# A change to a kernel

A Trainium2 kernel in Tile. Each change is traced through the code before it is run; then its result is given, and at the end why.

## The inputs

From the reference program:

~~~python
kernel_name = 'mk_gnn_resnorm_d2_gnn_r16_25a2c8'
~~~

The reference program's inputs, by name, type and shape:

~~~text
x: float32 [3125, 256]
src: int32 [103125]
dst: int32 [103125]
L0_gnn_Wq: float32 [256, 256]
L0_gnn_bq: float32 [256]
L0_gnn_Wk: float32 [256, 256]
L0_gnn_bk: float32 [256]
L0_gnn_Wv: float32 [256, 256]
L0_gnn_bv: float32 [256]
L0_gnn_Wp: float32 [256, 256]
L0_gnn_bp: float32 [256]
L0_gnn_ln_g: float32 [256]
L0_gnn_ln_b: float32 [256]
L0_gnn_W1: float32 [1024, 256]
L0_gnn_b1: float32 [1024]
L0_gnn_W2: float32 [256, 1024]
L0_gnn_b2: float32 [256]
L1_gnn_W_s: float32 [256, 256]
L1_gnn_W_t: float32 [256, 256]
L1_gnn_W_attn: float32 [1, 256]
L1_gnn_W_fc: float32 [256, 256]
L1_gnn_b_fc: float32 [256]
~~~

## The kernel

This version passes the check below. Parts that the changes do not touch are left out, as marked.

~~~python
import math
from contextlib import ExitStack
import concourse.bass as bass
import concourse.tile as tile
from concourse import mybir
from concourse.bass import ds
from concourse._compat import with_exitstack
F32 = mybir.dt.float32
F32R = mybir.dt.float32r
BF16 = mybir.dt.bfloat16
I32 = mybir.dt.int32
AF = mybir.ActivationFunctionType
OP = mybir.AluOpType
AX = mybir.AxisListType
PSUM = bass.MemoryType.PSUM
DRAM = bass.MemoryType.DRAM
P = 128
NB = 125
H = 8
HD = 32
EPS = 1e-5
CLIP = 10.0
DEN_LO = 1e-25
DEN_HI = 1e30
EMAX = 75.0
def col(ap1d):
    return ap1d.rearrange("(p o) -> p o", o=1)
@with_exitstack
def tile_gnn(ctx: ExitStack, tc: tile.TileContext, x, src, dst,
# ... lines 30 to 32 left out
    N, C = x.shape
    E = src.shape[0]
    FF = W1.shape[0]
    NW = N // NB
    EB = E // NB
    SL = CAP * P
    NS = NW * CAP
    NHI = -(-N // P)
    H3 = 3 * NHI
    KC = C // P
    FC = FF // P
    TW = C + 2
    SW = 2 * C + 2
    QS = 1.0 / math.sqrt(HD)
    SCLIP = CLIP * math.sqrt(HD)
    assert NW * NB == N and EB * NB == E and KC == 2 and CAP % 2 == 0 and SL <= E
    const = ctx.enter_context(tc.tile_pool(name="const", bufs=1))
    dram = ctx.enter_context(tc.tile_pool(name="dram", bufs=1, space=DRAM))
    ctx.enter_context(tc.manual_schedule())
    kv_d = dram.tile([N, 2 * C], F32, name="kv_d")
    drow_d = dram.tile([NW, SL], BF16, name="drow_d")
    lrow_d = dram.tile([NW, SL], BF16, name="lrow_d")
    tab_d = dram.tile([N, SW], F32, name="tab_d")
    t_d = dram.tile([N, 2 * TW], F32, name="t_d")
    xe_d = dram.tile([NW, P, CAP, C], F32, name="xe_d")
    ident = const.tile([P, P], F32, name="ident")
    jp = const.tile([P, P], I32, name="jp")
    nc.gpsimd.iota(jp, pattern=[[1, P]], base=0, channel_multiplier=-1)
    nc.vector.tensor_scalar(ident, jp, 0.0, None, op0=OP.is_equal)
    iota_f = const.tile([P, P], F32, name="iota_f")
    nc.gpsimd.iota(iota_f, pattern=[[1, P]], base=0, channel_multiplier=0,
                   allow_small_or_imprecise_dtypes=True)
    iota_b = const.tile([P, P], BF16, name="iota_b")
    nc.vector.tensor_copy(iota_b, iota_f)
    iota_p = const.tile([P, 1], F32, name="iota_p")
    nc.gpsimd.iota(iota_p, pattern=[[0, 1]], base=0, channel_multiplier=1,
                   allow_small_or_imprecise_dtypes=True)
    wbase = const.tile([P, NW], F32, name="wbase")
    nc.gpsimd.iota(wbase, pattern=[[NB, NW]], base=0, channel_multiplier=0,
                   allow_small_or_imprecise_dtypes=True)
    ones_c = const.tile([P, 1], F32, name="ones_c")
    nc.vector.memset(ones_c, 1.0)
    ones_r = const.tile([1, P], F32, name="ones_r")
    nc.vector.memset(ones_r, 1.0)
    eps_c = const.tile([P, 1], F32, name="eps_c")
    nc.vector.memset(eps_c, EPS)
    WkvT = const.tile([P, KC, 2 * C], F32, name="WkvT")
    WqT = const.tile([P, KC, C], F32, name="WqT")
    WpT = const.tile([P, KC, C], F32, name="WpT")
    W1T = const.tile([P, KC, FF], F32, name="W1T")
    W2T = const.tile([P, FC, C], F32, name="W2T")
    WsT = const.tile([P, KC, C], F32, name="WsT")
    WtT = const.tile([P, KC, TW], F32, name="WtT")
    WfcT = const.tile([P, KC, C], F32, name="WfcT")
    brow = const.tile([1, 4, C], F32, name="brow")
    b1p = const.tile([P, FC], F32, name="b1p")
    wat = const.tile([P, C], F32, name="wat")
    srcI = const.tile([P, NS], I32, name="srcI")
    rel = const.tile([P, NS], F32, name="rel")
    inw = const.tile([P, NS], F32, name="inw")
    flags = const.tile([1, 4], F32, name="flags")
    nc.vector.memset(flags, 0.0)
    def transpose_weight(wn, rows, dst_of, ps_pool, pool):
        R = rows // P
        cols = wn.shape[2]
        for k in range(cols // P):
            for r0 in range(0, R, 4):
                n = min(4, R - r0)
                ps = ps_pool.tile([P, 4, P], F32, name="wtp", bufs=2)
                for r in range(n):
                    nc.tensor.transpose(ps[:, r, :], wn[:, r0 + r, k * P:(k + 1) * P], ident)
                nc.scalar.activation(dst_of(k, r0 * P, n * P),
                                     ps[:, :n, :].rearrange("p r c -> p (r c)"), AF.Copy)
    with tc.tile_pool(name="su", bufs=2) as su, tc.tile_pool(name="sups", bufs=2, space=PSUM) as sups:
        def load_w(W, name):
            rows, cols = W.shape
            t = su.tile([P, rows // P, cols], F32, name=name, bufs=1)
            nc.sync.dma_start(t, W.rearrange("(r p) c -> p r c", p=P))
            return t
        dstI = su.tile([NB, EB], I32, name="dstI", bufs=1)
        nc.sync.dma_start(dstI, dst.rearrange("(p e) -> p e", p=NB))
        wk_n = load_w(Wk, "wk_n")
        wv_n = load_w(Wv, "wv_n")
        xin = su.tile([NB, NW, C], F32, name="xin", bufs=1)
        xv = x.rearrange("(w p) c -> p w c", p=NB)
        w0 = 0
        while w0 < NW:
            w1 = min(NW, w0 + 5)
            nc.sync.dma_start(xin[:, w0:w1, :], xv[:, w0:w1, :])
            w0 = w1
        bkv = su.tile([NB, 2, C], F32, name="bkv", bufs=1)
        nc.scalar.dma_start(bkv[:, 0, :], bk.partition_broadcast(NB))
        nc.scalar.dma_start(bkv[:, 1, :], bv.partition_broadcast(NB))
        for i, b in enumerate((bq, bp, b2, b_fc)):
            nc.scalar.dma_start(brow[:, i, :], b.rearrange("(o c) -> o c", o=1))
        nc.scalar.dma_start(wat, W_attn[0].partition_broadcast(P))
        transpose_weight(wk_n, C, lambda k, l, n: WkvT[:, k, l:l + n], sups, su)
        transpose_weight(wv_n, C, lambda k, l, n: WkvT[:, k, C + l:C + l + n], sups, su)
        dstF = su.tile([NB, EB], F32, name="dstF", bufs=1)
        nc.vector.tensor_copy(dstF, dstI)
        cnt = su.tile([NB, NW], F32, name="cnt", bufs=1)
        nc.vector.memset(cnt, 0.0)
        scr = su.tile([NB, EB], F32, name="scr", bufs=1)
        for w in range(1, NW):
            nc.vector.tensor_scalar(scr, dstF, float(NB * w), 0.0, op0=OP.is_lt, op1=OP.add,
                                    accum_out=cnt[:, w:w + 1])
        pso = sups.tile([1, NW], F32, name="misc", bufs=1)
        nc.tensor.matmul(pso, ones_c[:NB], cnt, start=True, stop=True)
        offI = su.tile([1, NW], I32, name="offI", bufs=1)
        nc.vector.tensor_scalar(offI, pso, float(E - SL), None, op0=OP.min)
        WG = 5
        for g0 in range(0, NW, WG):
            g1 = min(NW, g0 + WG)
            n = g1 - g0
            si = su.tile([CAP, WG, P], I32, name="si")
            di = su.tile([CAP, WG, P], I32, name="di")
# ... lines 149 to 152 left out
            sf = su.tile([CAP, WG, P], F32, name="sf")
            df = su.tile([CAP, WG, P], F32, name="df")
# ... lines 155 to 158 left out
            db = su.tile([CAP, WG, P], BF16, name="db")
            nc.vector.tensor_copy(db[:, :n], df[:, :n])
            nc.sync.dma_start(drow_d[g0:g1].rearrange("w (j p) -> j w p", p=P), db[:, :n])
            lI = su.tile([CAP, WG, P], I32, name="lI")
            nc.vector.tensor_scalar(lI[:, :n], si[:, :n], P - 1, None, op0=OP.bitwise_and)
            lb = su.tile([CAP, WG, P], BF16, name="lb")
            nc.vector.tensor_copy(lb[:, :n], lI[:, :n])
            nc.sync.dma_start(lrow_d[g0:g1].rearrange("w (j p) -> j w p", p=P), lb[:, :n])
            ps = sups.tile([P, 2, WG * CAP], F32, name="idxp", bufs=1)
# ... lines 168 to 173 left out
        for w in range(NW):
            if w % 2 == 0:
                m = min(2, NW - w)
                psx = sups.tile([P, 2, KC, NB], F32, name="psx")
                for i in range(m):
                    for k in range(KC):
                        nc.tensor.transpose(psx[:, i, k, :], xin[:, w + i, k * P:(k + 1) * P],
                                            ident[:NB, :NB])
                xT = su.tile([P, 2, KC, NB], F32, name="xT")
                nc.scalar.activation(xT[:, :m], psx[:, :m], AF.Copy)
            ps = sups.tile([NB, 2 * C], F32, name="pskv")
            for k in range(KC):
                nc.tensor.matmul(ps, xT[:, w % 2, k, :], WkvT[:, k, :], start=(k == 0), stop=(k == KC - 1))
            kvt = su.tile([NB, 2 * C], F32, name="kvt", bufs=3)
            nc.vector.tensor_tensor(kvt, ps, bkv.rearrange("p a c -> p (a c)"), op=OP.add)
            nc.scalar.dma_start(kv_p[:, w, :], kvt)
        nc.vector.tensor_scalar(inw, rel, 0.0, float(NB - 1), op0=OP.max, op1=OP.min)
        nc.vector.tensor_tensor(inw, inw, rel, op=OP.is_equal)
        cov = su.tile([P, 1], F32, name="cov", bufs=1)
        nc.vector.tensor_reduce(cov, inw, AX.X, OP.add)
        psc = sups.tile([1, 1], F32, name="misc", bufs=1)
        nc.tensor.matmul(psc, ones_c, cov, start=True, stop=True)
        nc.vector.tensor_scalar(flags[:, 0:1], psc, float(E), None, op0=OP.not_equal)
        wn = load_w(Wq, "wq_n")
# ... lines 198 to 202 left out
        wn = su.tile([P, KC, FF], F32, name="w2_n", bufs=1)
        nc.sync.dma_start(wn, W2.rearrange("(r p) c -> p r c", p=P))
        transpose_weight(wn, C, lambda k, l, n: W2T[:, k, l:l + n], sups, su)
        wn = load_w(W_s, "ws_n")
# ... lines 207 to 211 left out
        cols = su.tile([P, KC, 3], F32, name="cols", bufs=1)
# ... lines 213 to 215 left out
        b1c = su.tile([P, FC], F32, name="b1c", bufs=1)
        nc.scalar.dma_start(b1c, b1.rearrange("(f p) -> p f", p=P))
        psb = sups.tile([P, FC], F32, name="misc", bufs=1)
        for f in range(FC):
            for k in range(KC):
                nc.tensor.matmul(psb[:, f:f + 1], W1T[:, k, f * P:(f + 1) * P], cols[:, k, 1:2],
                                 start=(k == 0), stop=(k == KC - 1))
        nc.vector.tensor_tensor(b1p, psb, b1c, op=OP.add)
        for k in range(KC):
            nc.vector.tensor_scalar(W1T[:, k, :], W1T[:, k, :], cols[:, k, 0:1], None, op0=OP.mult)
        psu = sups.tile([P, KC], F32, name="misc", bufs=1)
        for k in range(KC):
# ... lines 228 to 230 left out
        nc.vector.memset(WtT[:, :, C:], 0.0)
        nc.vector.tensor_scalar(WtT[:, :, C], psu, 0.2, None, op0=OP.mult)
    def copy_act(o, i):
        nc.scalar.activation(o, i, AF.Copy)
    def layer_norm(pool, xin_, o):
        st = pool.tile([NB, 6], F32, name="lst")
        nc.vector.bn_stats(st, xin_)
        mv = pool.tile([NB, 2], F32, name="lmv")
        nc.vector.bn_aggr(mv, st)
        r = pool.tile([NB, 4], F32, name="lrr")
        nc.scalar.activation(r[:, 0:1], mv[:, 1:2], AF.Ln, bias=eps_c[:NB])
        nc.scalar.activation(r[:, 1:2], r[:, 0:1], AF.Exp, scale=-0.5)
        yield
        nc.vector.tensor_scalar(r[:, 2:3], mv[:, 1:2], EPS, r[:, 1:2], op0=OP.add, op1=OP.mult)
        nc.vector.tensor_scalar(r[:, 2:3], r[:, 2:3], r[:, 1:2], -0.5, op0=OP.mult, op1=OP.mult)
        nc.vector.tensor_scalar(r[:, 3:4], r[:, 2:3], 1.5, r[:, 1:2], op0=OP.add, op1=OP.mult)
        nc.vector.tensor_scalar(o, xin_, mv[:, 0:1], r[:, 3:4], op0=OP.subtract, op1=OP.mult)
        yield
    def transpose_rows(pool, pp, xin_, name):
        ps = pp.tile([P, KC, NB], F32, name="np", bufs=2)
        for k in range(KC):
            nc.tensor.transpose(ps[:, k, :], xin_[:, k * P:(k + 1) * P], ident[:NB, :NB])
        t = pool.tile([P, KC, NB], F32, name=name)
        copy_act(t, ps)
        return t
    def make_q(pool, pp, xw):
        xT = transpose_rows(pool, pp, xw, "qxT")
        yield None
        ps = pp.tile([NB, C], F32, name="np", bufs=2)
        for k in range(KC):
            nc.tensor.matmul(ps, xT[:, k, :], WqT[:, k, :], start=(k == 0), stop=False)
        nc.tensor.matmul(ps, ones_r[:, :NB], brow[:, 0, :], start=False, stop=True)
        q2 = pool.tile([NB, 2, C], F32, name="q2")
        nc.scalar.activation(q2[:, 0, :].bitcast(F32R), ps, AF.Copy)
        nc.vector.tensor_tensor(q2[:, 1, :].bitcast(F32R), ps, q2[:, 0, :], op=OP.subtract)
        yield q2
    def expand(ps, ohT, q2):
        nc.tensor.matmul(ps, ohT.bitcast(F32R), q2[:, 0, :].bitcast(F32R), start=True, stop=False)
        nc.tensor.matmul(ps, ohT.bitcast(F32R), q2[:, 1, :].bitcast(F32R), start=False, stop=True)
    def node_phase(pool, pp, acc, xw, tab_dst, t_dst):
        rd = pool.tile([NB, H], F32, name="rd")
        nc.vector.tensor_scalar(rd, acc[:, C:], 1e-6, None, op0=OP.max)
        nc.vector.reciprocal(rd, rd)
        wvn = pool.tile([NB, C], F32, name="wvn")
        nc.vector.tensor_tensor(wvn.rearrange("p (h d) -> p h d", h=H),
                                acc[:, :C].rearrange("p (h d) -> p h d", h=H),
                                rd[:, :, None].to_broadcast([NB, H, HD]), op=OP.mult)
        yield
        wT = transpose_rows(pool, pp, wvn, "nT")
        yield
        ps = pp.tile([NB, C], F32, name="np", bufs=2)
# ... lines 282 to 284 left out
        xr = pool.tile([NB, C], F32, name="xr")
        nc.vector.tensor_tensor(xr, ps, xw, op=OP.add)
        yield
        xh = pool.tile([NB, C], F32, name="xh")
        yield from layer_norm(pool, xr, xh)
        nc.vector.tensor_tensor(xr, xr, xw, op=OP.add)
        hT = transpose_rows(pool, pp, xh, "nT")
        yield
        g = pool.tile([P, FC, NB], F32, name="gel")
        pss = []
        for f0 in range(0, FC, 4):
            ps = pp.tile([P, 4, P], F32, name="np", bufs=2)
            for f in range(f0, f0 + 4):
# ... lines 298 to 300 left out
                if f % 2:
                    yield
            pss.append(ps)
        for f in range(FC):
            nc.scalar.activation(g[:, f, :], pss[f // 4][:, f % 4, :NB], AF.Gelu, bias=b1p[:, f:f + 1])
        yield
        ps = pp.tile([NB, C], F32, name="np", bufs=2)
        nc.tensor.matmul(ps, ones_r[:, :NB], brow[:, 2, :], start=True, stop=False)
        for f in range(FC):
            nc.tensor.matmul(ps, g[:, f, :], W2T[:, f, :], start=False, stop=(f == FC - 1))
            if f % 2:
                yield
        nc.vector.tensor_tensor(xr, ps, xr, op=OP.add)
        row = pool.tile([NB, SW], F32, name="row")
        yield from layer_norm(pool, xr, row[:, TW:])
        x1T = transpose_rows(pool, pp, row[:, TW:], "nT")
        yield
        pss = pp.tile([NB, C], F32, name="np", bufs=2)
# ... lines 319 to 321 left out
        pst = pp.tile([NB, TW], F32, name="np", bufs=2)
        for k in range(KC):
            nc.tensor.matmul(pst, x1T[:, k, :], WtT[:, k, :], start=(k == 0), stop=(k == KC - 1))
        copy_act(row[:, :C], pss)
        th = pool.tile([NB, 2, TW], F32, name="th")
        nc.scalar.activation(th[:, 0, :].bitcast(F32R), pst, AF.Copy)
        yield
        nc.vector.tensor_tensor(pss, pst[:, :C], row[:, :C], op=OP.add)
        nc.vector.tensor_tensor(th[:, 1, :].bitcast(F32R), pst, th[:, 0, :], op=OP.subtract)
        sl = pool.tile([NB, 1], F32, name="sl")
        nc.vector.scalar_tensor_tensor(wvn, pss, 0.0, wat[:NB], op0=OP.max, op1=OP.mult, accum_out=sl)
        nc.vector.scalar_tensor_tensor(row[:, C:C + 1], sl, -0.8, pst[:, C:C + 1],
                                       op0=OP.mult, op1=OP.subtract)
        nc.vector.memset(row[:, C + 1:C + 2], 0.0)
        nc.sync.dma_start(tab_dst, row)
        nc.sync.dma_start(t_dst, th.rearrange("p a c -> p (a c)"))
        yield
    def final_phase(pool, pp, agg, x1, out_dst):
        ag = pool.tile([NB, C], F32, name="ag")
        copy_act(ag, agg)
        yield
        aT = transpose_rows(pool, pp, ag, "aT")
        yield
        ps = pp.tile([NB, C], F32, name="np", bufs=2)
# ... lines 346 to 348 left out
        y = pool.tile([NB, C], F32, name="y")
        nc.vector.tensor_tensor(y, ps, x1, op=OP.add)
        o = pool.tile([NB, C], F32, name="o")
        yield from layer_norm(pool, y, o)
        nc.sync.dma_start(out_dst, o)
        yield
    def run_all(gen):
        r = None
        for v in gen:
            r = v
        return r
    def gather(o, table, idx):
        nc.gpsimd.indirect_dma_start(out=o, out_offset=None, in_=table,
                                     in_offset=bass.IndirectOffsetOnAxis(ap=idx, axis=0))
    x_w = x.rearrange("(w p) c -> w p c", p=NB)
    out_w = out.rearrange("(w p) c -> w p c", p=NB)
    tab_w = tab_d.rearrange("(w p) c -> w p c", p=NB)
    t_w = t_d.rearrange("(w p) c -> w p c", p=NB)
    PR = CAP // 2
    def fast_l0():
        with tc.tile_pool(name="l0", bufs=2) as pool, \
                tc.tile_pool(name="l0n", bufs=2) as npool, \
                tc.tile_pool(name="l0p", bufs=2, space=PSUM) as pp:
            Q, OT, XW, KVP, WVT, OH, ACC, SC = {}, {}, {}, {}, {}, {}, {}, {}
            NP_ = NW * PR
            def prologue(w):
                XW[w] = npool.tile([NB, C], F32, name="xw", bufs=3)
                nc.sync.dma_start(XW[w], x_w[w])
                rb = pool.tile([NB, SL], BF16, name="rb", bufs=1)
                nc.sync.dma_start(rb, drow_d[w].partition_broadcast(NB))
                yield
                ot = pool.tile([NB, SL], F32, name="ot")
                OT[w] = ot
                n = 4
                st = SL // n
                gq = make_q(npool, pp, XW[w])
                for i in range(n):
                    nc.vector.tensor_scalar(ot[:, i * st:(i + 1) * st].bitcast(F32R),
                                            rb[:, i * st:(i + 1) * st], iota_p[:NB], None,
                                            op0=OP.is_equal)
                    v = next(gq, None)
                    if v is not None:
                        Q[w] = v
                    yield
            def issue_gather(i):
                KVP[i] = pool.tile([P, 2, 2 * C], F32, name="kvp", bufs=5)
                w, j = divmod(i, PR)
                for a in range(2):
                    b = w * CAP + 2 * j + a
                    gather(KVP[i][:, a, :], kv_d[:, :], srcI[:, b:b + 1])
            def score_mm(i):
                w, j = divmod(i, PR)
                ps = pp.tile([P, 2, C], F32, name="qe")
                for a in range(2):
                    b = 2 * j + a
                    expand(ps[:, a, :], OT[w][:, b * P:(b + 1) * P], Q[w])
                SC[i] = ps
            def onehots(i):
                w, j = divmod(i, PR)
                if j % 2 == 0:
                    n = min(4, CAP - 2 * j)
                    ps = pp.tile([P, 4, P], F32, name="tp", bufs=1)
                    for a in range(n):
                        b = 2 * j + a
                        nc.tensor.transpose(ps[:, a, :NB], OT[w][:, b * P:(b + 1) * P], ident[:NB, :NB])
                    OH[i] = pool.tile([P, 4, P], F32, name="oh", bufs=3)
                    copy_act(OH[i][:, :n, :NB], ps[:, :n, :NB])
                    OH[i + 1] = OH[i]
            def score(i):
                pr = pool.tile([P, 2, C], F32, name="pr")
                kvp = KVP[i]
                nc.vector.tensor_tensor(pr, SC[i], kvp[:, :, :C], op=OP.mult)
                s = pool.tile([P, 2, H], F32, name="s", bufs=3)
                nc.vector.tensor_reduce(s, pr.rearrange("p a (h d) -> p a h d", h=H), AX.X, OP.add)
                nc.vector.tensor_scalar(s, s, SCLIP, -SCLIP, op0=OP.min, op1=OP.max)
                WVT[i] = pool.tile([P, 2, C + H], F32, name="wv", bufs=3)
                nc.scalar.activation(WVT[i][:, :, C:], s, AF.Exp, scale=QS)
            def weigh(i):
                wv = WVT[i]
                nc.vector.tensor_tensor(
                    wv[:, :, :C].rearrange("p a (h d) -> p a h d", h=H),
                    KVP[i][:, :, C:].rearrange("p a (h d) -> p a h d", h=H),
                    wv[:, :, C:, None].to_broadcast([P, 2, H, HD]), op=OP.mult)
            def segsum(i):
                w, j = divmod(i, PR)
                if j == 0:
                    ACC[w] = pp.tile([NB, C + H], F32, name="acc", bufs=2)
                for a in range(2):
                    nc.tensor.matmul(ACC[w], OH[i][:, (2 * j + a) % 4, :NB], WVT[i][:, a, :],
                                     start=(j == 0 and a == 0), stop=(j == PR - 1 and a == 1))
            run_all(prologue(0))
            bg = []
            AH = 3
            for i in range(min(AH, NP_)):
                issue_gather(i)
            score_mm(0)
            onehots(0)
            for i in range(NP_ + 1):
                w, j = divmod(i, PR)
                if i < NP_:
                    if j == 2 and w + 1 < NW:
                        bg.append(prologue(w + 1))
                    if i + AH < NP_:
                        issue_gather(i + AH)
                    score(i)
                    if i + 1 < NP_:
                        if (i + 1) % PR == 0:
                            run_all(bg.pop()) if bg and bg[-1].__name__ == "prologue" else None
                        score_mm(i + 1)
                        onehots(i + 1)
                if i > 0:
                    weigh(i - 1)
                    segsum(i - 1)
                    if i % PR == 0:
                        wd = i // PR - 1
                        bg.insert(0, node_phase(npool, pp, ACC[wd], XW[wd], tab_w[wd], t_w[wd]))
                for gen in list(bg):
                    for _ in range(2):
                        if next(gen, "end") == "end":
                            bg.remove(gen)
                            break
            for gen in bg:
                run_all(gen)
    wE = const.tile([P, NS], F32, name="wE")
    hib = const.tile([P, NHI * 0 + NS], BF16, name="hib")
    lof = const.tile([P, NS], F32, name="lof")
    rd3 = const.tile([P, 3, NHI], BF16, name="rd3")
    def split3(pool, o, v, tmp, shape):
        nc.vector.tensor_copy(o[0], v)
        nc.vector.tensor_tensor(tmp, v, o[0], op=OP.subtract)
        nc.vector.tensor_copy(o[1], tmp)
        nc.vector.tensor_tensor(tmp, tmp, o[1], op=OP.subtract)
        nc.vector.tensor_copy(o[2], tmp)
    def hi_onehot(pool, w):
        oh = pool.tile([P, CAP, NHI], BF16, name="ohh")
        nc.vector.tensor_tensor(oh, hib[:, w * CAP:(w + 1) * CAP, None].to_broadcast([P, CAP, NHI]),
                                iota_b[:, None, :NHI].to_broadcast([P, CAP, NHI]), op=OP.is_equal)
        return oh
    def fast_l1a():
        with tc.tile_pool(name="la", bufs=2) as pool, \
                tc.tile_pool(name="lap", bufs=2, space=PSUM) as pp, \
                tc.tile_pool(name="lad", bufs=1, space=PSUM) as pd:
            hI = pool.tile([P, NS], I32, name="hI", bufs=1)
            nc.vector.tensor_scalar(hI, srcI, 7, None, op0=OP.arith_shift_right)
            nc.vector.tensor_copy(hib, hI)
            nc.vector.tensor_scalar(hI, srcI, P - 1, None, op0=OP.bitwise_and)
            nc.vector.tensor_copy(lof, hI)
            den = pd.tile([P, H3], F32, name="den")
            NP_ = NW * PR
            SR, OT, TH, R, E2 = {}, {}, {}, {}, {}
            def prologue(w):
                TH[w] = pool.tile([NB, 2, TW], F32, name="th")
                nc.sync.dma_start(TH[w].rearrange("p a c -> p (a c)"), t_w[w])
                rb = pool.tile([NB, SL], BF16, name="rb", bufs=1)
                nc.sync.dma_start(rb, drow_d[w].partition_broadcast(NB))
                R[w] = pool.tile([P, CAP], F32, name="R")
                E2[w] = pool.tile([P, CAP], F32, name="E2")
                yield
                ot = pool.tile([NB, SL], F32, name="ot")
                OT[w] = ot
                n = 4
                st = SL // n
                for i in range(n):
                    nc.vector.tensor_scalar(ot[:, i * st:(i + 1) * st].bitcast(F32R),
                                            rb[:, i * st:(i + 1) * st], iota_p[:NB], None,
                                            op0=OP.is_equal)
                    yield
            def issue_gather(i):
                SR[i] = pool.tile([P, 2, SW], F32, name="sr", bufs=6)
                w, j = divmod(i, PR)
                for a in range(2):
                    b = w * CAP + 2 * j + a
                    gather(SR[i][:, a, :], tab_d[:, :], srcI[:, b:b + 1])
            def block(i):
                w, j = divmod(i, PR)
                sr = SR[i]
                nc.sync.dma_start(xe_d[w][:, 2 * j:2 * j + 2, :], sr[:, :, TW:])
                ps = pp.tile([P, 2, 512], F32, name="z")
                for a in range(2):
                    b = 2 * j + a
                    oh = OT[w][:, b * P:(b + 1) * P].bitcast(F32R)
                    nc.tensor.matmul(ps[:, a, :TW], oh, TH[w][:, 0, :].bitcast(F32R), start=True, stop=False)
                    nc.tensor.matmul(ps[:, a, :TW], oh, TH[w][:, 1, :].bitcast(F32R), start=False, stop=False)
                    nc.tensor.matmul(ps[:, a, :TW], ident, sr[:, a, :TW], start=False, stop=True)
                for a in range(2):
                    junk = pool.tile([P, C], BF16, name="junk")
# ... lines 535 to 537 left out
            def window_end(w):
                s = slice(w * CAP, (w + 1) * CAP)
                e = pool.tile([P, CAP], F32, name="e")
                nc.vector.scalar_tensor_tensor(e, R[w], 0.8, E2[w], op0=OP.mult, op1=OP.add)
                nc.vector.tensor_scalar(e, e, EMAX, None, op0=OP.min)
                ex = pool.tile([P, CAP], F32, name="ex")
# ... lines 544 to 547 left out
                w3 = pool.tile([P, CAP, 3], BF16, name="w3")
                split3(pool, [w3[:, :, k] for k in range(3)], wE[:, s], ex, None)
                yield
                r3 = pool.tile([P, CAP, 3, NHI], BF16, name="r3")
# ... lines 552 to 555 left out
                for b in range(CAP):
                    lo = pool.tile([P, P], BF16, name="lo", bufs=3)
# ... lines 558 to 565 left out
            AH = 4
# ... lines 567 to 586 left out
            d1 = pool.tile([P, NHI], F32, name="d1", bufs=1)
# ... lines 588 to 590 left out
            nid = pool.tile([P, NHI], F32, name="nid", bufs=1)
# ... lines 592 to 595 left out
            ok = pool.tile([P, 2, NHI], F32, name="ok", bufs=1)
            nc.vector.tensor_scalar(ok[:, 0], d1, DEN_LO, None, op0=OP.is_ge)
            nc.vector.tensor_scalar(ok[:, 1], d1, DEN_HI, None, op0=OP.is_le)
            okc = pool.tile([P, 1], F32, name="okc", bufs=1)
            nc.vector.tensor_reduce(okc, ok.rearrange("p a c -> p (a c)"), AX.X, OP.add)
            pso = pd.tile([1, 1], F32, name="pso")
# ... lines 602 to 604 left out
            rdn = pool.tile([P, NHI], F32, name="rdn", bufs=1)
            nc.vector.reciprocal(rdn, d1)
            split3(pool, [rd3[:, k, :] for k in range(3)], rdn, d1, None)
    def fast_l1b():
        G = 6
        with tc.tile_pool(name="lb", bufs=2) as pool, \
                tc.tile_pool(name="lbp", bufs=2, space=PSUM) as pp:
            AL, X1 = {}, {}
            def prologue(w):
                X1[w] = pool.tile([NB, C], F32, name="x1", bufs=3)
                nc.sync.dma_start(X1[w], tab_w[w][:, TW:])
                rb = pool.tile([P, SL], BF16, name="rb")
                nc.sync.dma_start(rb, lrow_d[w].partition_broadcast(P))
                oh = hi_onehot(pool, w)
                yield
                ot = pool.tile([P, SL], BF16, name="ot")
                nc.vector.tensor_scalar(ot, rb, iota_p, None, op0=OP.is_equal)
                yield
                rE = pool.tile([P, CAP], F32, name="rE")
                for b0 in range(0, CAP, G):
                    n = min(G, CAP - b0)
                    ps = pp.tile([P, G, 3, NHI], F32, name="rp")
                    for b in range(n):
                        nc.tensor.matmul(ps[:, b].rearrange("p a c -> p (a c)"), ot[:, (b0 + b) * P:(b0 + b + 1) * P],
                                         rd3.rearrange("p a c -> p (a c)"), start=True, stop=True)
                    m = pool.tile([P, G, 3, NHI], F32, name="m")
                    nc.vector.tensor_tensor(m[:, :n], ps[:, :n],
                                            oh[:, b0:b0 + n, None, :].to_broadcast([P, n, 3, NHI]),
                                            op=OP.mult)
                    nc.vector.tensor_reduce(rE[:, b0:b0 + n], m[:, :n].rearrange("p b a c -> p b (a c)"), AX.X, OP.add)
                    yield
                AL[w] = pool.tile([P, CAP], F32, name="al")
                nc.vector.tensor_tensor(AL[w], rE, wE[:, w * CAP:(w + 1) * CAP], op=OP.mult)
                yield
            BL = 4
            bg = []
            run_all(prologue(0))
            for w in range(NW):
                if w + 1 < NW:
                    bg.append(prologue(w + 1))
                acc = pp.tile([NB, C], F32, name="acc")
                for b0 in range(0, CAP, BL):
                    n = min(BL, CAP - b0)
                    xe = pool.tile([P, BL, C], F32, name="xe", bufs=4)
                    nc.sync.dma_start(xe[:, :n, :], xe_d[w][:, b0:b0 + n, :])
                    for b in range(b0, b0 + n):
                        A = pool.tile([P, P], F32, name="A", bufs=4)
# ... lines 652 to 665 left out
    def general():
        e_d = dram.tile([E], F32, name="e_d")
        m_d = dram.tile([N, 2], F32, name="m_d")
        def advance(wb):
            nc.vector.tensor_scalar(wb, wb, float(NB), None, op0=OP.add)
        def edge_ids(pool, j):
            ids = pool.tile([NB, 2], I32, name="ids")
            nc.sync.dma_start(ids[:, 0:1], col(src[ds(j * NB, NB)]))
            nc.sync.dma_start(ids[:, 1:2], col(dst[ds(j * NB, NB)]))
            return ids
        def one_hot(pool, oh, ids, wb):
            rl = pool.tile([NB, 1], F32, name="rl")
            nc.vector.tensor_tensor(rl, ids, wb, op=OP.subtract)
            nc.vector.tensor_scalar(oh, iota_f[:NB, :NB], rl, None, op0=OP.is_equal)
            return rl
        with tc.tile_pool(name="g0", bufs=1) as pool, tc.tile_pool(name="g0p", bufs=1, space=PSUM) as pp:
            wb = pool.tile([NB, 1], F32, name="wb")
            nc.vector.memset(wb, 0.0)
            oh = pool.tile([P, NB], F32, name="oh")
            nc.vector.memset(oh, 0.0)
            with tc.For_i(0, NW, 1) as w:
                xw = pool.tile([NB, C], F32, name="xw")
                nc.sync.dma_start(xw, x[ds(w * NB, NB), :])
                q2 = run_all(make_q(pool, pp, xw))
                acc = pool.tile([NB, C + H], F32, name="acc")
                nc.vector.memset(acc, 0.0)
                with tc.For_i(0, EB, 1) as j:
                    ids = edge_ids(pool, j)
                    kvp = pool.tile([NB, 2 * C], F32, name="kvp")
                    gather(kvp, kv_d[:, :], ids[:, 0:1])
                    one_hot(pool, oh[:NB], ids[:, 1:2], wb)
                    pt = pp.tile([NB, P], F32, name="pt")
                    nc.tensor.transpose(pt, oh, ident)
                    ohT = pool.tile([NB, P], F32, name="ohT")
                    nc.scalar.activation(ohT.bitcast(F32R), pt, AF.Copy)
                    pq = pp.tile([P, C], F32, name="pq")
                    expand(pq, ohT, q2)
                    pr = pool.tile([NB, C], F32, name="pr")
                    nc.vector.tensor_tensor(pr, pq[:NB], kvp[:, :C], op=OP.mult)
                    s = pool.tile([NB, H], F32, name="s")
                    nc.vector.tensor_reduce(s, pr.rearrange("p (h d) -> p h d", h=H), AX.X, OP.add)
                    nc.vector.tensor_scalar(s, s, SCLIP, -SCLIP, op0=OP.min, op1=OP.max)
                    wv = pool.tile([NB, C + H], F32, name="wv")
# ... lines 709 to 712 left out
                    pa = pp.tile([NB, C + H], F32, name="pa")
# ... lines 714 to 717 left out
        with tc.tile_pool(name="g1", bufs=1) as pool, tc.tile_pool(name="g1p", bufs=1, space=PSUM) as pp:
            with tc.For_i(0, EB, 1) as j:
                ids = edge_ids(pool, j)
                sr = pool.tile([NB, SW], F32, name="sr")
                gather(sr, tab_d[:, :], ids[:, 0:1])
                tg = pool.tile([NB, 2 * TW], F32, name="tg")
                gather(tg, t_d[:, :], ids[:, 1:2])
                z = pool.tile([NB, TW], F32, name="z")
                nc.vector.tensor_tensor(z, tg[:, :TW], tg[:, TW:], op=OP.add)
                nc.vector.tensor_tensor(z, z, sr[:, :TW], op=OP.add)
                junk = pool.tile([NB, C], F32, name="junk")
                r = pool.tile([NB, 1], F32, name="r")
                nc.vector.scalar_tensor_tensor(junk, z[:, :C], 0.0, wat[:NB], op0=OP.max, op1=OP.mult,
                                               accum_out=r)
                e = pool.tile([NB, 1], F32, name="e")
                nc.vector.scalar_tensor_tensor(e, r, 0.8, z[:, C:C + 1], op0=OP.mult, op1=OP.add)
                nc.sync.dma_start(col(e_d[ds(j * NB, NB)]), e)
            wb = pool.tile([NB, 1], F32, name="wb")
            nc.vector.memset(wb, 0.0)
            oh = pool.tile([NB, NB], F32, name="oh")
            rm = pool.tile([NB, NB], F32, name="rm")
            den = pool.tile([NB, 1], F32, name="den")
            mrow = pool.tile([NB, NB], F32, name="mrow")
            def edge_scores(j):
                ids = edge_ids(pool, j)
                e = pool.tile([NB, 1], F32, name="e")
                nc.sync.dma_start(e, col(e_d[ds(j * NB, NB)]))
                return ids, e
            with tc.For_i(0, NW, 1) as w:
                nc.vector.memset(rm, -3e38)
                with tc.For_i(0, EB, 1) as j:
                    ids, e = edge_scores(j)
                    one_hot(pool, oh, ids[:, 0:1], wb)
                    u = pool.tile([NB, NB], F32, name="u")
# ... lines 752 to 754 left out
                pt = pp.tile([NB, NB], F32, name="pt")
                nc.tensor.transpose(pt, rm, ident[:NB, :NB])
                md = pool.tile([NB, 2], F32, name="md")
                nc.vector.tensor_reduce(md[:, 0:1], pt, AX.X, OP.max)
                pm = pp.tile([NB, NB], F32, name="pm")
# ... lines 760 to 762 left out
                with tc.For_i(0, EB, 1) as j:
                    ids, e = edge_scores(j)
                    one_hot(pool, oh, ids[:, 0:1], wb)
                    u = pool.tile([NB, NB], F32, name="u")
                    me = pool.tile([NB, 1], F32, name="me")
                    nc.vector.scalar_tensor_tensor(u, oh, 1.0, mrow, op0=OP.mult, op1=OP.mult, accum_out=me)
                    nc.vector.tensor_scalar(e, e, me, 0.0, op0=OP.subtract, op1=OP.min)
                    ex = pool.tile([NB, 1], F32, name="ex")
                    nc.scalar.activation(ex, e, AF.Exp)
                    pd = pp.tile([NB, 1], F32, name="pd")
# ... lines 773 to 778 left out
            wb = pool.tile([NB, 1], F32, name="wb2")
            nc.vector.memset(wb, 0.0)
            acc = pool.tile([NB, C], F32, name="acc")
            with tc.For_i(0, NW, 1) as w:
                nc.vector.memset(acc, 0.0)
                x1 = pool.tile([NB, C], F32, name="x1")
                nc.sync.dma_start(x1, tab_d[ds(w * NB, NB), TW:])
                with tc.For_i(0, EB, 1) as j:
                    ids, e = edge_scores(j)
                    sr = pool.tile([NB, SW], F32, name="sr")
                    gather(sr, tab_d[:, :], ids[:, 0:1])
                    mg = pool.tile([NB, 2], F32, name="mg")
                    gather(mg, m_d[:, :], ids[:, 0:1])
                    al = pool.tile([NB, 1], F32, name="al")
# ... lines 793 to 796 left out
                    A = pool.tile([NB, NB], F32, name="A")
                    nc.vector.tensor_scalar(A, oh, al, None, op0=OP.mult)
                    pa = pp.tile([NB, C], F32, name="pa")
# ... lines 800 to 806 left out
    bad = const.tile([1, 2], I32, name="bad")
# ... lines 808 to 811 left out
_INS = ['x', 'src', 'dst', 'L0_gnn_Wq', 'L0_gnn_bq', 'L0_gnn_Wk', 'L0_gnn_bk', 'L0_gnn_Wv', 'L0_gnn_bv',
        'L0_gnn_Wp', 'L0_gnn_bp', 'L0_gnn_ln_g', 'L0_gnn_ln_b', 'L0_gnn_W1', 'L0_gnn_b1', 'L0_gnn_W2',
        'L0_gnn_b2', 'L1_gnn_W_s', 'L1_gnn_W_t', 'L1_gnn_W_attn', 'L1_gnn_W_fc', 'L1_gnn_b_fc']
def kernel(**inputs):
# ... lines 816 to 820 left out
    for name in _INS:
        a = _np.ascontiguousarray(inputs[name])
        arrays[f"in_{name}"] = a
        args.append(nc.dram_tensor(f"in_{name}", a.shape, mybir.dt.from_np(a.dtype), kind="ExternalInput").ap())
    shape = arrays["in_x"].shape
    args.append(nc.dram_tensor("out_0", shape, F32, kind="ExternalOutput").ap())
# ... lines 827 to 831 left out
~~~

## The check

Each version is built for the chip and then run in the instruction-level simulator with its race detector on. The run must end, and the outputs must be finite and agree with the reference within bounds. A version can fail by a data race, a semaphore race, a deadlock, NaN or inf, wrong values, a read of memory that it has not written, or a refusal by the build. The simulator fills memory that was never written with NaN and refuses most reads of bytes that still belong to an earlier tile. Tile gives a tile its slot at its first write; tiles of one tag take their slots in the order in which the code first writes them, while other ready work may be reordered; a deadlock over slots is found when the kernel is built.

## Change 1, to the kernel above

~~~diff
--- before.py
+++ after.py
@@ -14,6 +14,7 @@
 AX = mybir.AxisListType
 PSUM = bass.MemoryType.PSUM
 DRAM = bass.MemoryType.DRAM
+EXP_LN = "natural_log_exp_and_others"
 P = 128
 NB = 125
 H = 8
@@ -76,6 +77,10 @@
     nc.vector.memset(ones_r, 1.0)
     eps_c = const.tile([P, 1], F32, name="eps_c")
     nc.vector.memset(eps_c, EPS)
+    c15 = const.tile([P, 1], F32, name="c15")
+    nc.vector.memset(c15, 1.5)
+    identb = const.tile([P, P], BF16, name="identb")
+    nc.vector.tensor_copy(identb, ident)
     WkvT = const.tile([P, KC, 2 * C], F32, name="WkvT")
     WqT = const.tile([P, KC, C], F32, name="WqT")
     WpT = const.tile([P, KC, C], F32, name="WpT")
@@ -237,14 +242,18 @@
         nc.vector.bn_stats(st, xin_)
         mv = pool.tile([NB, 2], F32, name="lmv")
         nc.vector.bn_aggr(mv, st)
-        r = pool.tile([NB, 4], F32, name="lrr")
-        nc.scalar.activation(r[:, 0:1], mv[:, 1:2], AF.Ln, bias=eps_c[:NB])
-        nc.scalar.activation(r[:, 1:2], r[:, 0:1], AF.Exp, scale=-0.5)
-        yield
-        nc.vector.tensor_scalar(r[:, 2:3], mv[:, 1:2], EPS, r[:, 1:2], op0=OP.add, op1=OP.mult)
-        nc.vector.tensor_scalar(r[:, 2:3], r[:, 2:3], r[:, 1:2], -0.5, op0=OP.mult, op1=OP.mult)
-        nc.vector.tensor_scalar(r[:, 3:4], r[:, 2:3], 1.5, r[:, 1:2], op0=OP.add, op1=OP.mult)
-        nc.vector.tensor_scalar(o, xin_, mv[:, 0:1], r[:, 3:4], op0=OP.subtract, op1=OP.mult)
+        yield
+        r = pool.tile([NB, 6], F32, name="lrr")
+        v, r0 = r[:, 0:1], r[:, 1:2]
+        nc.scalar.activation(v, mv[:, 1:2], AF.Identity, bias=eps_c[:NB])
+        nc.scalar.activation(r[:, 2:3], v, AF.Ln)
+        nc.scalar.activation(r0, r[:, 2:3], AF.Exp, scale=-0.5)
+        nc.scalar.activation(r[:, 3:4], r0, AF.Copy, scale=v)
+        nc.scalar.activation(r[:, 4:5], r[:, 3:4], AF.Copy, scale=r0)
+        nc.scalar.activation(r[:, 4:5], r[:, 4:5], AF.Identity, scale=-0.5, bias=c15[:NB])
+        nc.scalar.activation(r[:, 5:6], r[:, 4:5], AF.Copy, scale=r0)
+        yield
+        nc.vector.tensor_scalar(o, xin_, mv[:, 0:1], r[:, 5:6], op0=OP.subtract, op1=OP.mult)
         yield
     def transpose_rows(pool, pp, xin_, name):
         ps = pp.tile([P, KC, NB], F32, name="np", bufs=2)
@@ -303,6 +312,7 @@
             pss.append(ps)
         for f in range(FC):
             nc.scalar.activation(g[:, f, :], pss[f // 4][:, f % 4, :NB], AF.Gelu, bias=b1p[:, f:f + 1])
+        nc.scalar.preload_act_table_set(EXP_LN)
         yield
         ps = pp.tile([NB, C], F32, name="np", bufs=2)
         nc.tensor.matmul(ps, ones_r[:, :NB], brow[:, 2, :], start=True, stop=False)
@@ -365,110 +375,142 @@
     tab_w = tab_d.rearrange("(w p) c -> w p c", p=NB)
     t_w = t_d.rearrange("(w p) c -> w p c", p=NB)
     PR = CAP // 2
+    class Background:
+        def __init__(self):
+            self.gens = []
+        def add(self, gen):
+            self.gens.append(gen)
+            return gen
+        def tick(self):
+            if self.gens and next(self.gens[0], self) is self:
+                self.gens.pop(0)
+        def finish(self, gen):
+            while gen in self.gens:
+                self.tick()
+        def drain(self):
+            while self.gens:
+                self.tick()
+    GB = 4
+    GROUPS = [(w, b, min(GB, CAP - b)) for w in range(NW) for b in range(0, CAP, GB)]
+    GPW = -(-CAP // GB)
+    def distances(pool, w, o):
+        rb = pool.tile([NB, SL], BF16, name="rb", bufs=1)
+        nc.sync.dma_start(rb, drow_d[w].partition_broadcast(NB))
+        yield
+        nc.vector.tensor_scalar(o, rb, iota_p[:NB], 0.0, op0=OP.subtract, op1=OP.abs_max)
+        yield
     def fast_l0():
         with tc.tile_pool(name="l0", bufs=2) as pool, \
                 tc.tile_pool(name="l0n", bufs=2) as npool, \
                 tc.tile_pool(name="l0p", bufs=2, space=PSUM) as pp:
-            Q, OT, XW, KVP, WVT, OH, ACC, SC = {}, {}, {}, {}, {}, {}, {}, {}
-            NP_ = NW * PR
+            Q, DT, XW, KVP, WVT, OT, OH, ACC, SC, ST = {}, {}, {}, {}, {}, {}, {}, {}, {}, {}
+            NG = len(GROUPS)
+            bg = Background()
             def prologue(w):
                 XW[w] = npool.tile([NB, C], F32, name="xw", bufs=3)
                 nc.sync.dma_start(XW[w], x_w[w])
-                rb = pool.tile([NB, SL], BF16, name="rb", bufs=1)
-                nc.sync.dma_start(rb, drow_d[w].partition_broadcast(NB))
-                yield
-                ot = pool.tile([NB, SL], F32, name="ot")
-                OT[w] = ot
-                n = 4
-                st = SL // n
-                gq = make_q(npool, pp, XW[w])
-                for i in range(n):
-                    nc.vector.tensor_scalar(ot[:, i * st:(i + 1) * st].bitcast(F32R),
-                                            rb[:, i * st:(i + 1) * st], iota_p[:NB], None,
-                                            op0=OP.is_equal)
-                    v = next(gq, None)
-                    if v is not None:
-                        Q[w] = v
+                DT[w] = pool.tile([NB, SL], BF16, name="dt")
+                yield from distances(pool, w, DT[w])
+                for v in make_q(npool, pp, XW[w]):
+                    Q[w] = v
                     yield
             def issue_gather(i):
-                KVP[i] = pool.tile([P, 2, 2 * C], F32, name="kvp", bufs=5)
-                w, j = divmod(i, PR)
-                for a in range(2):
-                    b = w * CAP + 2 * j + a
-                    gather(KVP[i][:, a, :], kv_d[:, :], srcI[:, b:b + 1])
+                w, b0, n = GROUPS[i]
+                KVP[i] = pool.tile([P, GB, 2 * C], F32, name="kvp", bufs=4)
+                for a in range(n):
+                    c = w * CAP + b0 + a
+                    gather(KVP[i][:, a, :], kv_d[:, :], srcI[:, c:c + 1])
+            def onehot_t(i):
+                w, b0, n = GROUPS[i]
+                OT[i] = pool.tile([NB, GB * P], F32, name="ot", bufs=3)
+                nc.scalar.activation(OT[i][:, :n * P].bitcast(F32R), DT[w][:, b0 * P:(b0 + n) * P], AF.Relu,
+                                     scale=-1.0, bias=ones_c[:NB])
             def score_mm(i):
-                w, j = divmod(i, PR)
-                ps = pp.tile([P, 2, C], F32, name="qe")
-                for a in range(2):
-                    b = 2 * j + a
-                    expand(ps[:, a, :], OT[w][:, b * P:(b + 1) * P], Q[w])
-                SC[i] = ps
-            def onehots(i):
-                w, j = divmod(i, PR)
-                if j % 2 == 0:
-                    n = min(4, CAP - 2 * j)
-                    ps = pp.tile([P, 4, P], F32, name="tp", bufs=1)
-                    for a in range(n):
-                        b = 2 * j + a
-                        nc.tensor.transpose(ps[:, a, :NB], OT[w][:, b * P:(b + 1) * P], ident[:NB, :NB])
-                    OH[i] = pool.tile([P, 4, P], F32, name="oh", bufs=3)
-                    copy_act(OH[i][:, :n, :NB], ps[:, :n, :NB])
-                    OH[i + 1] = OH[i]
-            def score(i):
-                pr = pool.tile([P, 2, C], F32, name="pr")
-                kvp = KVP[i]
-                nc.vector.tensor_tensor(pr, SC[i], kvp[:, :, :C], op=OP.mult)
-                s = pool.tile([P, 2, H], F32, name="s", bufs=3)
-                nc.vector.tensor_reduce(s, pr.rearrange("p a (h d) -> p a h d", h=H), AX.X, OP.add)
-                nc.vector.tensor_scalar(s, s, SCLIP, -SCLIP, op0=OP.min, op1=OP.max)
-                WVT[i] = pool.tile([P, 2, C + H], F32, name="wv", bufs=3)
-                nc.scalar.activation(WVT[i][:, :, C:], s, AF.Exp, scale=QS)
+                w, b0, n = GROUPS[i]
+                SC[i] = pp.tile([P, GB, C], F32, name="qe")
+                for a in range(n):
+                    expand(SC[i][:, a, :], OT[i][:, a * P:(a + 1) * P], Q[w])
+            def onehot(i):
+                w, b0, n = GROUPS[i]
+                ps = pp.tile([P, GB, P], BF16, name="tp", bufs=1)
+                for a in range(n):
+                    nc.tensor.transpose(ps[:, a, :NB], DT[w][:, (b0 + a) * P:(b0 + a + 1) * P], identb[:NB, :NB])
+                OH[i] = pool.tile([P, GB, P], F32, name="oh", bufs=4)
+                nc.scalar.activation(OH[i][:, :n, :NB], ps[:, :n, :NB], AF.Relu, scale=-1.0, bias=ones_c)
+            def products(i):
+                n = GROUPS[i][2]
+                ST[i] = pool.tile([P, GB, C], F32, name="pr")
+                nc.vector.tensor_tensor(ST[i][:, :n], SC[i][:, :n], KVP[i][:, :n, :C], op=OP.mult)
+            def head_sums(i):
+                n = GROUPS[i][2]
+                s = pool.tile([P, GB, H], F32, name="s", bufs=3)
+                nc.vector.tensor_reduce(s[:, :n], ST[i][:, :n].rearrange("p a (h d) -> p a h d", h=H), AX.X, OP.add)
+                ST[i] = s
+            def exps(i):
+                n = GROUPS[i][2]
+                s = ST[i]
+                nc.vector.tensor_scalar(s[:, :n], s[:, :n], SCLIP, -SCLIP, op0=OP.min, op1=OP.max)
+                WVT[i] = pool.tile([P, GB, C + H], F32, name="wv", bufs=3)
+                nc.scalar.activation(WVT[i][:, :n, C:], s[:, :n], AF.Exp, scale=QS)
             def weigh(i):
+                n = GROUPS[i][2]
                 wv = WVT[i]
                 nc.vector.tensor_tensor(
-                    wv[:, :, :C].rearrange("p a (h d) -> p a h d", h=H),
-                    KVP[i][:, :, C:].rearrange("p a (h d) -> p a h d", h=H),
-                    wv[:, :, C:, None].to_broadcast([P, 2, H, HD]), op=OP.mult)
-            def segsum(i):
-                w, j = divmod(i, PR)
-                if j == 0:
-                    ACC[w] = pp.tile([NB, C + H], F32, name="acc", bufs=2)
-                for a in range(2):
-                    nc.tensor.matmul(ACC[w], OH[i][:, (2 * j + a) % 4, :NB], WVT[i][:, a, :],
-                                     start=(j == 0 and a == 0), stop=(j == PR - 1 and a == 1))
-            run_all(prologue(0))
-            bg = []
+                    wv[:, :n, :C].rearrange("p a (h d) -> p a h d", h=H),
+                    KVP[i][:, :n, C:].rearrange("p a (h d) -> p a h d", h=H),
+                    wv[:, :n, C:, None].to_broadcast([P, n, H, HD]), op=OP.mult)
+            def segsum(i, lo, hi):
+                w, b0, n = GROUPS[i]
+                if b0 == 0 and lo == 0:
+                    ACC[w] = pp.tile([NB, C + H], F32, name="acc", bufs=1)
+                for a in range(lo, min(hi, n)):
+                    nc.tensor.matmul(ACC[w], OH[i][:, a, :NB], WVT[i][:, a, :],
+                                     start=(b0 + a == 0), stop=(b0 + a == CAP - 1))
+                if hi >= n and b0 + n == CAP:
+                    bg.add(node_phase(npool, pp, ACC[w], XW[w], tab_w[w], t_w[w]))
+            nc.scalar.preload_act_table_set(EXP_LN)
+            PRO = {0: bg.add(prologue(0))}
+            bg.finish(PRO[0])
             AH = 3
-            for i in range(min(AH, NP_)):
+            for i in range(min(AH, NG)):
                 issue_gather(i)
+            onehot_t(0)
+            onehot_t(1)
             score_mm(0)
-            onehots(0)
-            for i in range(NP_ + 1):
-                w, j = divmod(i, PR)
-                if i < NP_:
-                    if j == 2 and w + 1 < NW:
-                        bg.append(prologue(w + 1))
-                    if i + AH < NP_:
-                        issue_gather(i + AH)
-                    score(i)
-                    if i + 1 < NP_:
-                        if (i + 1) % PR == 0:
-                            run_all(bg.pop()) if bg and bg[-1].__name__ == "prologue" else None
-                        score_mm(i + 1)
-                        onehots(i + 1)
-                if i > 0:
+            onehot(0)
+            for i in range(NG + 2):
+                w, b0, n = GROUPS[min(i, NG - 1)]
+                live = i < NG
+                if live and b0 == 0 and w + 1 < NW:
+                    PRO[w + 1] = bg.add(prologue(w + 1))
+                if i + AH < NG:
+                    issue_gather(i + AH)
+                if i + 2 < NG:
+                    w2 = GROUPS[i + 2][0]
+                    if w2 != w:
+                        bg.finish(PRO[w2])
+                    onehot_t(i + 2)
+                if live:
+                    products(i)
+                if i >= 2:
+                    segsum(i - 2, 0, 2)
+                bg.tick()
+                if live:
+                    head_sums(i)
+                if i >= 2:
+                    segsum(i - 2, 2, GB)
+                bg.tick()
+                if 1 <= i <= NG:
                     weigh(i - 1)
-                    segsum(i - 1)
-                    if i % PR == 0:
-                        wd = i // PR - 1
-                        bg.insert(0, node_phase(npool, pp, ACC[wd], XW[wd], tab_w[wd], t_w[wd]))
-                for gen in list(bg):
-                    for _ in range(2):
-                        if next(gen, "end") == "end":
-                            bg.remove(gen)
-                            break
-            for gen in bg:
-                run_all(gen)
+                if i + 1 < NG:
+                    score_mm(i + 1)
+                bg.tick()
+                if live:
+                    exps(i)
+                if i + 1 < NG:
+                    onehot(i + 1)
+                bg.tick()
+            bg.drain()
     wE = const.tile([P, NS], F32, name="wE")
     hib = const.tile([P, NHI * 0 + NS], BF16, name="hib")
     lof = const.tile([P, NS], F32, name="lof")
~~~

### Trace

1. The hunks in order.
 - Constants: `EXP_LN`, `c15` [P,1], `identb` [P,P] BF16.
 - `layer_norm`: the rsqrt refinement moves to ScalarE, `lrr` grows to 6 columns, and there are three yields instead of two.
 - `node_phase`: a table preload after Gelu.
 - `Background`: a FIFO of generators in which only `gens[0]` advances. `GROUPS` holds up to 4 blocks, and `distances` is new.
 - `fast_l0`: tags `dt`, `ot`(3), `kvp`(5 to 4), `qe` (wider), `tp` (BF16), `oh`(4), `pr`, `s`, `wv`, and `acc` (2 to 1 buffer). `segsum` is split in two halves, and `node_phase` is started from inside `segsum`.

2. New constants. `c15` is written by its memset, and `identb` by a copy of `ident`, which is written earlier. `preload_act_table_set(EXP_LN)` names a set that holds exp and ln, and the two do share a set of that name according to the Trainium skill's ScalarE page. Gelu lives in another set, and the preload follows it. These close.

3. `layer_norm` arithmetic. v = var+eps, r0 = exp(-0.5 ln v), column 3 = r0·v, column 4 = r0²·v, then -0.5·that+1.5, and column 5 = times r0. That is the same Newton step as before. Column 4 is rewritten in place, elementwise. Each column is written before its read. The values are sound.

4. One-hots. Is Relu(1-|d|) exact? `distances` gives |rb-p| with `op0=OP.subtract, op1=OP.abs_max`; an equal index gives 0, and other integers give at least 1, also after BF16 rounding. Relu(1-0)=1 and Relu(1-k)=0. The PE transpose writes BF16 to BF16 PSUM with 125 columns. The odd count zeroes one half-word, column 125, which `:NB` does not read; each `a` starts 256 bytes apart. No wrong value here.

5. PSUM in `fast_l0`. `qe` is 4·256·4 = 4096 bytes, 2 banks, times 2 buffers = 4. `tp` takes 1, `acc` (264·4 = 1056 bytes) takes 1, and `np` takes 2. The total is 8 of 8 banks. It fits, and it explains why `acc` lost a buffer. Each `expand` writes 256 floats at a multiple of 1024 bytes, so none crosses a bank.

6. `kvp` with 4 buffers. At i=1 `issue_gather(4)` needs the slot of `KVP[0]`, whose last reader `weigh(0)` is emitted later in the same trip. The gather sits on the Pool queue. `weigh(0)` on VectorE needs `exps(0)` and gather 0, both earlier; neither needs gather 4. With separate engine queues Pool simply waits, so this is no cycle. An allocator that refused any wait on a later line would already stop here, but the printed text does not show one.

7. `ot` has 3 buffers. `onehot_t(i+2)` comes after the last use of `OT[i-1]`, in `score_mm(i-1)` at trip i-2. `oh` has 4: `OH[i+1]` replaces `OH[i-3]`, whose `segsum` came at trip i-1. `wv` has 3: `exps(i)` replaces `WVT[i-3]`, which is also finished. These hold.

8. Is `acc` with one buffer safe? The slot of `ACC[w]` is free only after every accessor of it, among them the `node_phase(w)` reads `acc[:, C:]` and `acc[:, :C]`. Those are emitted only when that generator gets its first tick. `CAP` is set in unseen lines; the assert only says it is even, so both residues mod 4 are followed.

9. Case CAP mod 4 = 2, for instance 18: groups 4,4,4,4,2 and GPW=5. Group 4 has b0=16, n=2. At trip 6 `segsum(4, 0, 2)` issues blocks 16 and 17, and `if hi >= n and b0 + n == CAP` is 2>=2 and 18==18, so node_phase(0) is added. Then `segsum(4, 2, GB)` runs no matmul, since `range(2, min(4, 2))` is empty, yet 4>=2 and 18==18 hold again: node_phase(0) is added a second time. Both instances read `ACC[0]`.

10. The ticks follow. The prologue needs 5. Prologue(2), added at trip 5, takes 4 ticks there and its fifth at trip 6 before the second add. The first node_phase(0) then gets 3 ticks. At trip 7 `segsum(5, 0, 2)` creates and writes `ACC[1]`. The second node_phase(0) has not started; the FIFO holds it behind the rest of the first, over ten ticks away.

11. Is that a cycle? The TensorE matmul into `ACC[1]` waits for the slot of `ACC[0]`, so for VectorE reads of the duplicate. Before those, VectorE has `products(8)` of the next trip, which reads `SC[8]` from `score_mm(8)`, issued on TensorE at trip 7 after the blocked matmul. TensorE waits for VectorE and VectorE for TensorE. `tc.manual_schedule()` is entered, so the written order is presumably kept on each engine. With a larger CAP of this residue the duplicate is still behind a whole node_phase, while `ACC[w+1]` is written one trip later.

12. Case CAP mod 4 = 0, for instance 20. There is one add, at trip 6 in the second half, and node_phase(0) gets 3 ticks before trip 7, so `ACC[1]` is fine. A node_phase takes about 24 ticks with FC=8, or 20 with FC=4. Trips 7 to 9 give 12 (15 in all) and trip 10 gives 4 (19). Prologue(3), queued at trip 10, takes 5 more, and node_phase(1), queued at trip 11, stands behind it. With either FC it has no tick before trip 12, where `ACC[2]` is first written. `bg.finish(PRO[w2])` at trip 8 does not help, and the one at trip 13 comes after the write. The same cycle arises. One window gives 20 ticks while the work takes 25 to 29. Only with about seven or more full groups per window and residue 0 would the queue keep up.

13. Correction to the scope of step 8: the old code had two `acc` buffers and advanced every generator of `bg` twice per trip, with `bg.insert(0, ...)` putting node_phase first. Those reads were thus emitted in the trip of the last `segsum`. Both protections are gone.

14. Weighing. The values, bank count and other tags hold. The single `acc` slot waits on reads emitted behind the work that it blocks: by the duplicate when CAP mod 4 is 2, and by tick shortage when windows are short. A slot cycle is found at build, before any value is compared. Only a long window with CAP divisible by 4 would escape. The forecast is a deadlock over the `acc` slot.

Verdict before the run: it deadlocks (chance of passing: 10 in 100).

### Result

The version deadlocked.

~~~text
DeadlockException: Deadlock detected!
Tile acc_1598 (needed by I-1599, InstMatmult from kernel.py::467) is waiting for a slot of tag 'acc' (without tag= or offset=, a tile's tag is its name) of pool 'l0p' (bufs=1); all of that tag's slots are held by acc_1190.
Tile kvp_1645 (needed by I-1648, InstDMACopy from kernel.py::371) is waiting for a slot of tag 'kvp' (without tag= or offset=, a tile's tag is its name) of pool 'l0' (bufs=4); all of that tag's slots are held by kvp_1420, kvp_1463, kvp_1524, kvp_1581.
If the tiles on a line above must be live at the same time, raise bufs= for their tag or give some of them another tag.
  line 869, in kernel: with tile.TileContext(nc) as tc:
~~~

## Trying a fix

Step 9 found this. acc_1598, needed by I-1599, is the next window's accumulator; its only slot is held by acc_1190, which the duplicate node_phase must still read. The message also shows kvp_1645 waiting behind. Only the half that holds a group's last block may queue it.

~~~diff
--- before.py
+++ after.py
@@ -467,5 +467,5 @@
                     nc.tensor.matmul(ACC[w], OH[i][:, a, :NB], WVT[i][:, a, :],
                                      start=(b0 + a == 0), stop=(b0 + a == CAP - 1))
-                if hi >= n and b0 + n == CAP:
+                if lo < n <= hi and b0 + n == CAP:
                     bg.add(node_phase(npool, pp, ACC[w], XW[w], tab_w[w], t_w[w]))
             nc.scalar.preload_act_table_set(EXP_LN)
~~~

With n = 2 only the first half queues node_phase; with n = 4 only the second. The numbering of the kvp tiles suggests nine groups per window, likely CAP = 34: 36 ticks against about 28 of background work, so the reads come before the next window's first matmul. No space is added. Remaining risks are a shorter window than inferred, which would starve the queue as in step 12, and a later numeric or race fault hidden so far. Chance of passing: 84 in 100.

The patched version was refused by the build.

~~~text
DOES NOT COMPILE: (TensorScalarPtr: I-1006)Source Kernel "kernel:"File "kernel.py",line 400 [INTERNAL_ERROR] [NCC_IXCG864] ISA check failed
 6# 0x000055E00676159B in bin/walrus_driver
[cut]
~~~

### A second try, on top of the first

The slot deadlock no longer shows: the version gets past scheduling, and a fault it hid appears. The compiler's ISA check refuses I-1006, a TensorScalarPtr at kernel.py line 400. Counting from the last hunk's header, line 400 is the tensor_scalar in distances, with op0=OP.subtract on iota_p[:NB] and op1=OP.abs_max on 0.0. The message names no field and its end is cut. subtract with a pointer scalar passes in layer_norm, and the removed one-hots passed with iota_p[:NB] and one comparison, so abs_max is likely the refused part. Both Relu readers compute Relu(1 - value), so a repair needs exactly 0 for an equal index and at least 1 otherwise. OP.not_equal gives 0 or 1 in one instruction; it already stands in the flags line. abs_max occurs nowhere else in print.

~~~diff
--- before.py
+++ after.py
@@ -398,5 +398,5 @@
         nc.sync.dma_start(rb, drow_d[w].partition_broadcast(NB))
         yield
-        nc.vector.tensor_scalar(o, rb, iota_p[:NB], 0.0, op0=OP.subtract, op1=OP.abs_max)
+        nc.vector.tensor_scalar(o, rb, iota_p[:NB], None, op0=OP.not_equal)
         yield
     def fast_l0():
~~~

The instruction now has the form of the accepted is_equal one-hots, with a comparison that the flags line already uses. Its 0 and 1 are exact in BF16, and Relu maps them to 1 and 0 in both layouts. Instruction count, tiles and waits stay the same, so the schedule should hold. The main risk is a later instruction that the first refusal hid, such as AF.Copy with a per-partition scale in layer_norm. Chance of passing: 81 in 100.

The patched version passed the check.

The run confirms the two edits together in the simulator; neither the patched version nor any other was run on a chip. The first edit cures the slot cycle, giving up no overlap. The second cures the refusal but gives up the distance: `dt` now holds 0 or 1. It drops `OP.subtract`, `OP.abs_max` and the 0.0 together, so `abs_max` alone is not proven guilty. `CAP = 34` rests on a left-out value. That `CAP` leaves 2 when divided by 4 does not: `CAP` is even, and for a last group of four the first edit changes nothing, yet it removed the deadlock. The late first read remains for short windows.

## Why change 1 failed

The deciding rule comes from the code and the message: under `tc.manual_schedule()` a reader that frees a slot must not be written, on its own engine, behind work that depends on the write waiting for that slot or on what follows that write in its queue. Before the change two `acc` buffers protected these lines, and `bg.insert(0, ...)` with every generator advanced emitted the reads of `ACC[w]` in the trip of its last `segsum`.

The deadlock went when the duplicate alone was removed. The kvp wait was thus a consequence, as `issue_gather` kept its place, and the FIFO shortage did not close a cycle at the sizes of the check.

The second fault has its own rule: a combination of operations that is sound in arithmetic must also be one that the build accepts for that instruction. The run shows the refusal and that a single `OP.not_equal` avoids it, not which field was refused.

On a chip. The build stops while the instructions are being ordered, so no program exists and nothing reaches a chip.

The trace in hindsight. The forecast was right. Steps 8 to 11 decided it: one `acc` slot, the doubled add, and the TensorE/VectorE cycle. The FIFO shortage of step 12 closed no cycle at the sizes of the check, since the patched version passed with the queue as it was. Its 24 and 20 ticks recount correctly from the printed yields and the tick that ends each generator, but "about seven or more full groups" holds for FC=4 (25 ticks per window); for FC=8, 29 ticks need eight. The cycle at `ACC[2]` of step 12 stands for CAP=20.

Steps 9, 10 and 12 used assumed values of `CAP`, and 12 also of FC. Step 11's order rested on a presumption about `tc.manual_schedule()`, which the result supports. Step 6's doubt is settled: the patched version keeps the gather ahead of `weigh(i - 1)` and passes.

Step 4 checked the values that `subtract` and `abs_max` give, but not whether the build accepts the instruction. The refusal showed only once the deadlock was gone.

To carry over. When a change cuts an accumulator's tag to one buffer and moves its readers into a queued generator, check that the reads are emitted before work that depends on the next tile's write. When it splits a loop into halves, check that the end-of-window condition fires exactly once for a short last group. When it brings in a new pair of ALU operations, check that the build accepts them as well as what they compute.
